# A change to a kernel

A Trainium2 kernel in raw Bass. Each change is traced through the code before it is run; then its result is given, and at the end why.

## The inputs

From the reference program:

~~~python
kernel_name = 'mk_adaln_d1_jaxref_r4_bd4b18'
~~~

The reference program's inputs, by name, type and shape:

~~~text
L0_attn_x: float32 [8, 1024, 256]
L0_attn_A: float32 [256, 256]
L0_attn_B: float32 [256, 256]
L0_attn_C: float32 [256, 256]
L0_attn_gamma: float32 [256]
L0_attn_beta: float32 [256]
L0_ffn_wf: float32 [256, 256]
L0_ffn_uf: float32 [256, 256]
L0_ffn_bf: float32 [256]
L0_ffn_wi: float32 [256, 256]
L0_ffn_ui: float32 [256, 256]
L0_ffn_bi: float32 [256]
L0_ffn_wc: float32 [256, 256]
L0_ffn_uc: float32 [256, 256]
L0_ffn_bc: float32 [256]
L0_ffn_wo: float32 [256, 256]
L0_ffn_uo: float32 [256, 256]
L0_ffn_bo: float32 [256]
L0_ffn_in_c: float32 [256]
L0_c: float32 [8, 256]
L0_wmod: float32 [256, 1536]
~~~

## The kernel

This version passes the check below. Parts that the changes do not touch are left out, as marked.

~~~python
import concourse.bass as bass
from concourse import mybir
from contextlib import ExitStack
class At:
    def __init__(self, i, c):
        self.i, self.c = i, c
    def lin(self, k, c0=0):
        c = k * self.c + c0
        return c if isinstance(self.i, int) else self.i * (2 * k) + c
    def half(self, k, back, c0=0):
        c = k * ((self.c - back) // 2) + c0
        return c if isinstance(self.i, int) else self.i * k + c
def adaln_kernel(nc, x, A, B, C, gamma, beta, wf, uf, bf, wi, ui, bi, wc, uc, bc, wo, uo, bo, in_c, cond, wmod, out):
    f32 = mybir.dt.float32
    f32r = mybir.dt.float32r
    i32 = mybir.dt.int32
    ALU = mybir.AluOpType
    ACT = mybir.ActivationFunctionType
    AX = mybir.AxisListType
    P = 128
    NB, S, D = x.shape
    K = P // NB
    L = S // K
    H = D // P
    SKIP = 18
    PAIRS = L // 2
    SP0 = SKIP // 2
    RP1 = PAIRS - SP0
    W = 2 * D
    EPS = 1e-5
    TOL = 2.0 ** -18
    R1LAG = 5
    UNITS1 = PAIRS + 4
    EARLY = ["B", "A", "C"]
    LATE = ["wf", "wi", "wc", "uf", "ui", "uc", "wo", "uo"]
    FIRST = ["cond", "ca", "x0", "sa", "B", "x1", "A", "x2", "wm1", "x3", "wm2", "x4", "C", "x5"]
    LOADS = {3: ["bias"], 4: ["x6"], 5: ["x7", "wf"], 6: ["wi"], 7: ["wc"], 8: ["uf"], 9: ["ui"], 10: ["uc"],
             11: ["wo"], 12: ["uo"], 26: ["tabs"]}
    PEELED = 18
    RAW = 12
    THREE = 8
    TB = 16
    NT = L // TB
    HT = TB // 2
    POS = TB * K
    ML = 8
    XL = 10
    OL = XL + 9
    NU = NT * NB
    AP = UNITS1 - RP1 - R1LAG
    U0 = AP - 1
    KEPT = RP1 + SP0 - AP
    LATE1 = {28: (0,), 32: (1,), 33: (2, 3), 34: (4, 5), 35: (6, 7)}
    CSEQ = [(0, 0, 0, 7), (0, 0, 2, 7), (0, 1, 0, 8), (0, 0, 4, 8), (0, 0, 6, 8), (0, 1, 2, 9), (0, 1, 4, 10), (0, 1, 6, 11)]
    CSEQ += [(T, j, 2 * q, 8 * T + 4 + 4 * j + q) for T in range(1, NT) for j in range(2) for q in range(4)]
    UNITS2 = NU + XL + 1
    NWX = 11
    LAST = NU - NB
    ON_POOL = (LAST, LAST + 2)
    HELD = NU - 4
    ON_DVE = (LAST + 1, LAST + 3, HELD, HELD + 1, HELD + 2)
    STORES = (LAST + 1, LAST + 3, HELD, LAST, HELD + 1, HELD + 2, LAST + 2)
    TANHS = (LAST + 1, LAST + 3, LAST, HELD, LAST + 2, HELD + 1, HELD + 2)
# ... lines 64 to 67 left out
    h_park = nc.dram_tensor("h_park", [L, P, D], f32, kind="Internal").ap()
    h_park_t = h_park.rearrange("t (b k) d -> b t k d", b=NB)
    rows_d = nc.dram_tensor("rows_d", [NB, 4, D], f32, kind="Internal").ap()
    ctx = ExitStack()
    with ctx:
        def sb(name, shape, dt=f32):
            return ctx.enter_context(nc.sbuf_tensor(name, shape, dt))
        def sem(name):
            return ctx.enter_context(nc.semaphore(name))
# ... lines 77 to 80 left out
        AT = sb("AT", [P, H, D])
        uoT = sb("uoT", [P, H, D])
        SPLIT = ["C", "wf", "wi", "wc", "uf", "ui", "uc", "wo"]
# ... lines 84 to 134 left out
        def htok(p):
            return hin[:, p % 3 if p < THREE else p % 2, :]
# ... lines 137 to 141 left out
        at = RAW * W
        raw = {n: state[:, at + i * W:at + (i + 1) * W].rearrange("p (m d) -> p m d", m=H) for i, n in enumerate(EARLY)}
        at += len(EARLY) * W
        for i, n in enumerate(LATE):
            raw[n] = wx[:, i, :].rearrange("p (m d) -> p m d", m=H)
        rows = wx[0:NB, len(LATE):len(LATE) + 2, :].rearrange("b i (j d) -> b (i j) d", j=2)
# ... lines 148 to 161 left out
        def bank(name):
            return ctx.enter_context(nc.psum_tensor(name, [P, 512], f32))
        psWR, psOF = (ctx.enter_context(nc.psum_tensor(n, [P, 2 * 512], f32)) for n in ("psWR", "psOF"))
# ... lines 165 to 167 left out
        BANK = {"B": psI, "A": psG, "C": psI}
        LBANK = (psG, psI)
# ... lines 170 to 262 left out
        s_U = sem("s_U")
        s_u = sem("s_u")
        s_W = sem("s_W")
        s_wx = sem("s_wx")
# ... lines 267 to 269 left out
        s_cl = sem("s_cl")
        s_Ul = sem("s_Ul")
        s_uz = sem("s_uz")
        s_up = sem("s_up")
        s_ub = sem("s_ub")
# ... lines 275 to 287 left out
        of_middle = [*s_x, *s_tA, *s_tW, *s_h, s_r, s_pre, s_tanh, s_hsh, s_hsl, s_skip, s_C, s_z, s_stA, s_mvA, s_veA, s_rA, s_ngA, s_nA,
                     s_zn, s_xg, s_zg, s_x1, s_stB, s_mvB, s_veB, s_rB, s_ngB, s_nB, s_xn, s_T, s_hi, s_lo, *s_gate,
                     s_f, s_i, s_g, s_fc, s_ig, s_c, s_chi, s_clo, k_diff, k_sum]
        of_end = [s_U, s_u, s_W, s_wx, s_ua, s_ot, s_ob, s_cl, s_Ul, s_uz, s_up, s_ub, s_oz, s_tL, s_fin, s_fp, *s_tG, k_flag, s_apart]
        r_over = sem("r_over")
        r_next = sem("r_next")
        def ranges(cuts, end):
            return list(zip(cuts, cuts[1:] + [end]))
        RUNS1 = ranges([*range(PEELED), *range(RP1, UNITS1)], UNITS1)
        def walk(eng, runs, unit):
            for a, b in runs:
                n = (b - a) // 2
                if n < 2:
                    n = 0
                if n:
                    with eng.Fori(0, n) as i:
                        unit(At(i, a), a)
                        unit(At(i, a + 1), a + 1)
                for c in range(a + 2 * n, b):
                    unit(At(0, c), c)
        def pair1(v, ref, back):
            return v.lin(1, SP0 - back) if ref - back < RP1 else v.lin(1, -RP1 - back)
        def has(ref, first, n):
            return first <= ref < first + n
        def tile1(ref):
            return xpre[ref - 2] if 2 <= ref < 6 else xin[:, ref % 2, :]
        def sums1(q):
            return ((psW, psR), (psO, psF))[q % 2]
        def row(p, off=0, n=W):
            return state[:, bass.ds(p * W + off, n)]
        def xb_of(t, m):
            return state[:, (t // 2) * W + m * D + (t % 2) * P:(t // 2) * W + m * D + (t % 2 + 1) * P]
        def pair_of(t, first):
            return t[:, :, :, first:first + 2, :].rearrange("p m b t k -> p m b (t k)")
        def by_chunk(t):
            return t.rearrange("p (b k) -> p b k", b=NB)
        def by_half(t):
            return t.rearrange("p (m b k) -> p m b k", m=H, b=NB)
        def tiles_of(n):
            b = n % NB
            return state[:, (n // NB) * HT * W:(n // NB + 1) * HT * W].rearrange("p (j b d) -> p j b d", j=2, b=NB)[:, :, b, :]
        def two(t):
            return t.rearrange("p (j d) -> p j d", j=2)
        def both(t):
            return t.rearrange("p (o d) -> p o d", o=1).broadcast_to([P, 2, D])
        def projected(T, j, b=None):
            return 1 + max(c for c, (t, i, first, _) in enumerate(CSEQ) if (t, i) == (T, j) and b in (None, first))
        def gb_of(o):
            i = o - LAST
            if i < 0:
                return tG[:, o % 2, :]
            return hin[:, i // 2, i % 2 * D:(i % 2 + 1) * D] if i < 6 else xin[:, 0, (i - 6) * D:(i - 5) * D]
        def sum_of(o):
            return wx[:, o % NWX, :] if o < HELD else (psC, psO, psW, psR)[o - HELD][:, :]
        def tanh_of(o):
            if o < LAST or o in ON_POOL:
                return wx[:, o % NWX, :]
            return {LAST + 1: psI, LAST + 3: psT}[o][:, :] if o < HELD else sum_of(o)
        def split_of(n, few, state_of):
            if n < NU - 2:
                return few[:, n % 2, :, :]
            i = (n - NU + 2) * H * POS
            return state_of[:, 0].rearrange("p m b t k -> p (m b t k)")[:, i:i + H * POS].rearrange("p (k n) -> p k n", k=H)
        def hi_at(n):
            return split_of(n, hi, hsh)
        def lo_at(n):
            return split_of(n, lo, hsl)
        def part_of(n, i, m):
            banks = ((psF, psF), (psI, psT), (psG, psR))[i] if n == NU - 1 else ((psF, psI, psG)[i],) * H
            return banks[m][:, m * POS:(m + 1) * POS]
        def n_pre(t):
            return 2 * (t - 2 * AP)
        def n_chi(n):
            return n - n // NB + 1
        def apart(eng):
            eng.sem_inc(s_apart, 1)
        def rounds(eng, body, name):
            left = eng.alloc_register("rounds_" + name)
            eng.reg_mov(left, K)
            with eng.Fori(0, left) as r:
                body()
                eng.wait_ge(k_flag, 1)
                eng.reg_mov(left, eng.value_load(again[0:1, 0:1], min_val=0, max_val=K))
                eng.drain().then_inc(r_over, 1)
                eng.wait_ge(r_next, r + 1)
        block = ctx.enter_context(nc.Block())
        @block.sync
        def _(sp):
# ... lines 376 to 404 left out
            def unit1(v, ref):
                if has(ref, 8, PAIRS - 8):
                    sp.wait_ge(a_tmp, v.lin(2, -2))
                    p = pair1(v, ref, 0)
                    sp.dma_start(xin[:, ref % 2, :], x_v[:, bass.ds(p * W, W)]).then_inc(a_x[ref % 2], 16)
                if has(ref, 2, PAIRS):
                    sp.wait_ge(a_h, v.lin(2, -2))
                    p = pair1(v, ref, 2)
                    sp.dma_start(h_park[bass.ds(p * 2, 2), :, :].rearrange("t p d -> p t d"),
                                 two(htok(ref - 2))).then_inc(a_park3[(ref - 2) % 3] if ref - 2 < THREE else a_park[ref % 2], 16)
                for what in LOADS.get(ref, []):
                    load(what)
            def clear(sems):
                for s in sems:
                    sp.sem_clear(s)
            def steps(n, j):
                first = (n // NB) * TB + j * HT
                return slice(first, first + HT)
            def load_h(c):
                T, j, b, _ = CSEQ[c]
                if c >= 3:
                    sp.wait_ge(s_z, c - 2)
                for i in range(2):
                    sp.dma_start(hin[:, c % 3, i * D:(i + 1) * D],
                                 h_park_t[b + i, T * TB + j * HT:T * TB + (j + 1) * HT, :, :]).then_inc(s_h[c % 3], 16)
            def load_x(m):
                if m >= 2:
                    sp.wait_ge(s_x1, m - 1)
                for j in range(2):
                    sp.dma_start(xin[:, m % 2, j * D:(j + 1) * D],
                                 x_t[m % NB, steps(m, j), :, :]).then_inc(s_x[m % 2], 16)
                sp.dma_start(tA[:, m % 2, :],
                             rows_d[m % NB:m % NB + 1, 0:2, :].rearrange("o i d -> o (i d)").broadcast_to([P, W])
                             ).then_inc(s_tA[m % 2], 16)
            def load_w(n):
                if n == 0:
                    sp.wait_ge(q_wobd, 16)
                if n >= 2:
                    sp.wait_ge(s_wx, n - 1)
                sp.dma_start(tW[:, n % 2, :], rows_d[n % NB:n % NB + 1, 3, :].broadcast_to([P, D])).then_inc(s_tW[n % 2], 16)
            def load_g(o):
                if o >= 2:
                    sp.wait_ge(s_ob, o - 1)
                sp.dma_start(tG[:, o % 2, :], rows_d[o % NB:o % NB + 1, 2, :].broadcast_to([P, D])).then_inc(s_tG[o % 2], 16)
            def load_last():
                sp.wait_ge(s_z, len(CSEQ))
                sp.wait_ge(s_x1, NU)
                for i in range(3):
                    sp.dma_start(two(hin[:, i, :]), rows_d[2 * i:2 * i + 2, 2, :].rearrange("(o b) d -> o b d", o=1)
                                 .broadcast_to([P, 2, D])).then_inc(s_tL, 16)
                sp.dma_start(two(xin[:, 0, :]), rows_d[6:8, 2, :].rearrange("(o b) d -> o b d", o=1)
                             .broadcast_to([P, 2, D])).then_inc(s_tL, 16)
            def store(o):
                if o < LAST:
                    sp.wait_ge(s_fin, o + 1)
                elif o in ON_POOL:
                    sp.wait_ge(s_fp, ON_POOL.index(o) + 1)
                else:
                    sp.wait_ge(s_fin, LAST + ON_DVE.index(o) + 1)
                for j in range(2):
                    sp.dma_start(out_t[o % NB, steps(o, j), :, :],
                                 tiles_of(o)[:, j, :]).then_inc(s_out, 16)
            def unit2(u):
                if u == U0:
# ... lines 469 to 474 left out
                    load_h(4)
                for c, (_, _, _, at) in enumerate(CSEQ):
                    if c >= 5 and at == u + 2:
                        load_h(c)
# ... lines 479 to 499 left out
            with sp.Fori(0, left) as r:
# ... lines 501 to 512 left out
                for o in STORES:
                    store(o)
                for j, done, n in ((0, s_fin, LAST + len(ON_DVE) + 1), (1, s_fp, len(ON_POOL) + 1)):
                    sp.wait_ge(done, n)
                    sp.dma_start(out_t[(NU - 1) % NB, steps(NU - 1, j), :, :], tiles_of(NU - 1)[:, j, :]).then_inc(s_out, 16)
# ... lines 518 to 525 left out
        def _(pool):
# ... lines 527 to 536 left out
            def unit1(v, ref):
                if has(ref, 1, PAIRS):
                    pool.wait_ge(a_mv, v.lin(2))
                    pool.tensor_tensor(ve[:, :], mv[:, :, 1], epst[:, :], ALU.add).then_inc(a_ve, 1)
                    pool.wait_ge(a_ve, v.lin(1))
                    pool.tensor_tensor(rstd[:, :], ve[:, :], mhalf[:, :], ALU.pow).then_inc(a_rstd, 1)
                    if ref == 1:
                        pool.wait_ge(q_tab, 2)
                    for tt in range(2):
                        pool.wait_ge(a_sc, v.lin(2, tt - 1))
                        h = htok(ref - 1)[:, tt * D:(tt + 1) * D]
                        pool.tensor_tensor(h, h, sa, ALU.add).then_inc(a_h, 1)
            def low(p):
                if p == AP:
                    pool.wait_ge(s_hsl, AP)
                pool.wait_ge(s_hsh, p + 1)
                j, t = p // 4 % 2, p % 4 * 2
                pool.tensor_tensor(pair_of(hsl[:, j], t), pair_of(hs, 2 * p % 4), pair_of(hsh[:, j], t).bitcast(f32),
                                   ALU.subtract).then_inc(s_hsl, 1)
            def xg_of(m):
                pool.wait_ge(s_x[m % 2], 32 * (m // 2 + 1))
                pool.wait_ge(s_tA[m % 2], 16 * (m // 2 + 1))
                xg = two(xin[:, m % 2, :])
                pool.tensor_tensor(xg, xg, both(tA[:, m % 2, D:W]), ALU.add).then_inc(s_xg, 1)
            def unit2(u):
                m, o = u - ML, u - OL
# ... lines 563 to 565 left out
                if norm:
                    pool.wait_ge(s_mvA, 2 * m + 2)
                    pool.tensor_tensor(veA[:, :], mvA[:, :, 1], epst[:, :], ALU.add).then_inc(s_veA, 1)
                    pool.wait_ge(s_veA, m + 1)
                    pool.wait_ge(s_zn, 2 * m)
# ... lines 571 to 592 left out
                if has(o + 1, 0, LAST):
# ... lines 594 to 597 left out
                    pool.wait_ge(s_wx, o + 2)
                    pool.wait_ge(s_u, (o + 1) // NB + 1)
                    t = wx[:, (o + 1) % NWX, :]
                    pool.tensor_tensor(t, t, uvec[:, :], ALU.add).then_inc(s_ua, 1)
                if norm:
                    pool.wait_ge(s_mvB, 2 * m + 2)
                    pool.tensor_tensor(veB[:, :], mvB[:, :, 1], epst[:, :], ALU.add).then_inc(s_veB, 1)
                    pool.wait_ge(s_veB, m + 1)
                    pool.wait_ge(s_xn, 2 * m)
# ... lines 607 to 612 left out
            def last_outputs():
                pool.wait_ge(s_u, NT + 1)
                for o in ON_POOL:
                    pool.tensor_tensor(sum_of(o), sum_of(o), uvec[:, :], ALU.add).then_inc(s_up, 1)
                pool.wait_ge(s_tL, 16 * 4)
                for i, o in enumerate(ON_POOL):
                    t = two(tanh_of(o))
                    pool.wait_ge(s_ot, LAST + TANHS.index(o) + 1)
                    pool.tensor_tensor(t, t, both(gb_of(o)), ALU.mult).then_inc(s_ob, 1)
                    pool.wait_ge(s_ob, LAST + i + 1)
                    pool.tensor_tensor(tiles_of(o), t, tiles_of(o), ALU.add).then_inc(s_fp, 1)
                t = wx[:, (NU - 1) % NWX, D:W]
                pool.wait_ge(s_ot, LAST + len(TANHS) + 1)
                pool.tensor_tensor(t, t, gb_of(NU - 1), ALU.mult).then_inc(s_ob, 1)
                pool.wait_ge(s_ob, LAST + len(ON_POOL) + 1)
                pool.tensor_tensor(tiles_of(NU - 1)[:, 1, :], t, tiles_of(NU - 1)[:, 1, :], ALU.add).then_inc(s_fp, 1)
            def body():
                walk(pool, RUNS1, unit1)
                for u in range(U0, UNITS2):
                    unit2(u)
                last_outputs()
            rounds(pool, body, "pool")
        @block.scalar
        def _(act):
# ... lines 637 to 639 left out
            def weight(name):
                act.wait_ge(q_wT, EARLY.index(name) + 1)
                src = BANK[name][:, :].rearrange("p (k d) -> p k d", k=H)
                dst = whi[name] if name in whi else AT
                act.activation(dst[:, :, :], src, ACT.Copy).then_inc(q_whi, 1)
            def late(i):
                act.wait_ge(q_lT, i + 1)
                dst = whi[LATE[i]] if LATE[i] in whi else uoT
                act.activation(dst[:, :, :], LBANK[i % 2][:, :].rearrange("p (k d) -> p k d", k=H), ACT.Copy).then_inc(q_lhi, 1)
            def prepare():
                act.wait_ge(q_cond, 16)
                act.activation(csig, cn, ACT.Sigmoid).then_inc(q_sig, 1)
            def tanhs(v, tt):
                for m in range(H):
                    act.wait_ge(a_r, v.lin(4, -4 * R1LAG + 2 * tt + m + 1))
                    act.activation(hs[:, m, :, tt, :], by_chunk(sums1(v.c - R1LAG)[m][:, tt * P:(tt + 1) * P]), ACT.Tanh).then_inc(a_tanh, 1)
            def starts():
                for m in range(H):
                    act.activation(hs[:, m, :, 3, 1:K], by_chunk(sums1(RP1 - 1)[m][:, P:2 * P])[:, :, 0:K - 1], ACT.Tanh).then_inc(a_start, 1)
# ... lines 659 to 704 left out
            def summed(t):
                if t == 1:
                    act.wait_ge(a_end, 3)
                if t >= 4:
                    act.wait_ge(s_hsl, (t - 4) // 2 + 1)
                for m in range(H):
                    act.wait_ge(s_r, 2 * t + m + 1)
                    act.activation(hs[:, m, :, t % 4, :], by_chunk(sums1(RP1 + t // 2)[m][:, t % 2 * P:(t % 2 + 1) * P]), ACT.Tanh).then_inc(s_tanh, 1)
            def step(t):
                act.wait_ge(s_hsl, (t - 4) // 2 + 1)
                if t < 2 * XL:
                    for m in range(H):
                        act.wait_ge(s_pre, n_pre(t) + m + 1)
                        act.activation(hs[:, m, :, t % 4, :], by_chunk(pre[:, m * P:(m + 1) * P]), ACT.Tanh).then_inc(s_tanh, 1)
                else:
                    act.wait_ge(s_pre, n_pre(t) + 2)
                    act.activation(hs[:, :, :, t % 4, :], by_half(pre[:, :]), ACT.Tanh).then_inc(s_tanh, H)
            def high(p):
                act.wait_ge(s_tanh, 4 * p + 4)
                if p >= 8:
                    act.wait_ge(s_C, projected(p // 8 - 1, p // 4 % 2))
                j, t = p // 4 % 2, p % 4 * 2
                act.activation(pair_of(hsh[:, j], t), pair_of(hs, 2 * p % 4), ACT.Copy).then_inc(s_hsh, 1)
            def normal(dst, m, nm, rstd, done):
                for j in range(2):
                    act.activation(dst[:, j * D:(j + 1) * D], tiles_of(m)[:, j, :], ACT.Identity, bias=nm[:, j:j + 1],
                                   scale=rstd[:, j:j + 1]).then_inc(done, 1)
            def xn_of(m):
                act.wait_ge(s_nB, m + 1)
                act.wait_ge(s_T, m)
                normal(xn2, m, nmB, rstdB, s_xn)
            def ngA_of(m):
                act.wait_ge(s_mvA, 2 * m + 2)
                act.wait_ge(s_nA, m)
                act.activation(ngA[:, :], mvA[:, :, 0], ACT.Copy, scale=-1.0).then_inc(s_ngA, 1)
            def ng_of(m):
                act.wait_ge(s_mvB, 2 * m + 2)
                act.wait_ge(s_nB, m)
                act.activation(ngB[:, :], mvB[:, :, 0], ACT.Copy, scale=-1.0).then_inc(s_ngB, 1)
            def hi_of(n):
                act.wait_ge(s_T, n + 1)
                if n == 0:
                    act.wait_ge(q_cb, 2)
                if n >= NU - 2:
                    act.wait_ge(s_C, len(CSEQ))
                elif n >= 2:
                    act.wait_ge(s_W, n - 1)
                for k in range(H):
                    act.activation(hi_at(n)[:, k, :], psT[:, k * POS:(k + 1) * POS], ACT.Copy,
                                   scale=cb1T[:, k, n % NB:n % NB + 1]).then_inc(s_hi, 1)
            def gate(n, i):
                dst, src, fn, done = ((psF[:, :], psF, ACT.Sigmoid, s_f), (psI[:, :], psI, ACT.Sigmoid, s_i),
                                      (gg[:, :, :].rearrange("p m n -> p (m n)"), psG, ACT.Tanh, s_g))[i]
                act.wait_ge(s_gate[i], n + 1)
                for m in range(H):
                    act.activation(dst[:, m * POS:(m + 1) * POS], src[:, m * POS:(m + 1) * POS], fn,
                                   bias=biasT[:, i, m, n % NB:n % NB + 1]).then_inc(done, 1)
            def tanh_wx(o):
                act.wait_ge(s_ua, o + 1)
                act.activation(wx[:, o % NWX, :], wx[:, o % NWX, :], ACT.Tanh).then_inc(s_ot, 1)
            def last_gate(i, m):
                n, t = NU - 1, part_of(NU - 1, i, m)
                act.wait_ge(s_gate[i], n + 1 + m)
                act.activation(t if i == 1 else gg[:, m, :], t, ACT.Sigmoid if i == 1 else ACT.Tanh,
                               bias=biasT[:, i, m, n % NB:n % NB + 1]).then_inc(s_i if i == 1 else s_g, 1)
            def unit2(u):
                rec = has(u, AP, PAIRS - AP)
                m, n, o = u - ML, u - XL, u - OL
                if u == ML + 1:
                    ng_of(0)
                if rec:
                    step(2 * u)
                if n == 0:
                    act.wait_ge(q_bias0, 1)
                    gate(n, 0)
                if u == ML + 1:
                    xn_of(0)
                    high(ML)
                    ngA_of(1)
                if u == ML + 2:
                    ngA_of(2)
                if has(m - 1, 1, NU - 1):
                    xn_of(m - 1)
                if has(n - 1, 0, NU) and (n - 1) % NB < NB - 1:
                    act.wait_ge(s_c, n)
                    act.activation(chi[:, :, :], cst[:, :, :], ACT.Copy).then_inc(s_chi, 1)
                if has(o, 0, LAST - 1):
                    tanh_wx(o)
                if u == ML + 1:
                    step(2 * u + 1)
                    hi_of(0)
                if u == ML + 2:
                    step(2 * u + 1)
                if has(m, 0, NU):
                    if m not in (1, 2):
                        ngA_of(m)
                    act.wait_ge(s_nA, m + 1)
                    act.wait_ge(s_x1, m)
                    normal(zn, m, nmA, rstdA, s_zn)
                if rec and u not in (ML + 1, ML + 2):
                    step(2 * u + 1)
                if u == ML:
                    for i, src in enumerate((psW[0:NB, :], psI[0:NB, 0:D])):
                        act.wait_ge(q_gb, 3 + i)
                        act.activation(shr[:, 2 * i:2 * i + 2 - i, :], src.rearrange("b (i d) -> b i d", d=D), ACT.Copy).then_inc(q_shr, 1)
                if has(n + 1, 1, NU - 1):
                    hi_of(n + 1)
                if rec and u != ML:
                    high(u)
                if has(n, NB, LAST) and n % NB == 0:
                    g = n // NB - 1
                    act.wait_ge(s_U, g + 1)
                    act.wait_ge(s_ua, NB * g)
                    act.activation(uvec[:, :], psO[:, :], ACT.Copy).then_inc(s_u, 1)
                if has(n, 0, NU):
                    if n > 0:
                        act.wait_ge(s_c, n)
                        gate(n, 0)
                    if n < NU - 1:
                        gate(n, 1)
                        gate(n, 2)
                    else:
                        last_gate(1, 0)
                        tanh_wx(LAST - 1)
                        last_gate(2, 0)
                        last_gate(1, 1)
                        last_gate(2, 1)
                if has(m, 1, NU - 1):
                    ng_of(m)
            def last_outputs():
                act.wait_ge(s_ua, LAST)
                for j, src in enumerate((psF, psG)):
                    act.wait_ge(s_Ul, j + 1)
                    act.activation(uvec[:, j * D:(j + 1) * D], src[:, 0:D], ACT.Copy).then_inc(s_u, 1)
                for i, o in enumerate(TANHS):
                    if o in ON_POOL:
                        act.wait_ge(s_up, ON_POOL.index(o) + 1)
                    elif o < HELD:
                        act.wait_ge(s_uz, ON_DVE.index(o) + 1)
                    else:
                        act.wait_ge(s_ub, o - HELD + 1)
                    act.activation(tanh_of(o), tanh_of(o), ACT.Tanh).then_inc(s_ot, 1)
                act.wait_ge(s_ub, 4)
                act.activation(wx[:, (NU - 1) % NWX, D:W], psR[:, D:W], ACT.Tanh).then_inc(s_ot, 1)
                act.activation(psR[:, 0:D], psR[:, 0:D], ACT.Tanh).then_inc(s_ot, 1)
                act.wait_ge(s_fin, LAST + 1)
                for s in of_middle[0:len(of_middle) // 2]:
                    act.sem_clear(s)
            def body():
                prepare()
                walk(act, RUNS1, unit1)
                for u in range(U0, UNITS2):
                    unit2(u)
                last_outputs()
            rounds(act, body, "act")
        @block.vector
        def _(dve):
            dve.wait_ge(q_ident, 7)
            def halfw(t, tt):
                return t[:, tt * D:(tt + 1) * D]
            def prepare():
                dve.wait_ge(q_sig, 1)
                dve.tensor_tensor(csig, cn, csig, ALU.mult).then_inc(q_silu, 1)
                dve.wait_ge(q_scTp, 1)
                dve.tensor_copy(scE, psR[:, 0:H * NB].rearrange("p (k b o) -> p k b o", k=H, o=1)
                                .broadcast_to([P, H, NB, K])).then_inc(q_scT, 1)
                dve.tensor_copy(scT, psR[:, 0:H * NB].rearrange("p (k b) -> p k b", k=H)).then_inc(q_scT, 1)
                dve.wait_ge(a_x[0], 16)
                for tt in range(2):
                    dve.bn_stats(st[:, tt, :], halfw(xin[:, 0, :], tt)).then_inc(a_stats, 1)
                dve.wait_ge(a_stats, 2)
                apart(dve)
                for tt in range(2):
                    dve.bn_aggr(mv[:, tt, :], st[:, tt, :]).then_inc(a_mv, 1)
                dve.wait_ge(q_mod, 1)
                dve.tensor_scalar(ca1, psC[:, D:W], 1.0, None, ALU.add).then_inc(q_tab, 1)
                dve.wait_ge(q_tab, 1)
            def weight_low(i, name):
                dve.wait_ge(q_whi, EARLY.index(name) + 1)
                dve.tensor_tensor(wlo[name][:, :, :], BANK[name][:, :].rearrange("p (k d) -> p k d", k=H),
                                  whi[name][:, :, :].bitcast(f32), ALU.subtract).then_inc(q_wlo, 1)
            def split_tables():
                dve.wait_ge(q_bias, 16 * 7)
                dve.wait_ge(q_cb, 2)
                dve.tensor_copy(c0z[:, :, 0], c0[:, :]).then_inc(q_sbc, 1)
                dve.tensor_copy(sbT_hi[:, :, :], sbT[:, :, :]).then_inc(q_sbc, 1)
                dve.wait_ge(q_sbc, 1)
                dve.tensor_copy(c0z_hi[:, :, :], c0z[:, :, :]).then_inc(q_sbc, 1)
                dve.wait_ge(q_sbc, 2)
                dve.tensor_tensor(sbT_lo[:, :, :], sbT[:, :, :], sbT_hi[:, :, :].bitcast(f32), ALU.subtract).then_inc(q_sbc, 1)
                dve.wait_ge(q_sbc, 3)
                dve.tensor_tensor(c0z_lo[:, :, :], c0z[:, :, :], c0z_hi[:, :, :].bitcast(f32), ALU.subtract).then_inc(q_sbc, 1)
            def tables(i):
                g = i % 2
                given, sign, size = mods[:, 3 * g, :], signs[:, g, :], sizes[:, g, :]
                if i == 0:
                    dve.wait_ge(q_col, 2)
                elif i == 8:
                    dve.wait_ge(q_bias, 16 * 7)
                if i >= 2:
                    dve.wait_ge(q_colt, min(i - 1, 7))
                if i < 2:
                    dve.tensor_scalar(sign, given, 0.0, 2.0, ALU.is_ge, ALU.mult).then_inc(q_colt, 1)
                elif i < 4:
                    dve.scalar_tensor_tensor(size, sign, -1.0, given, ALU.add, ALU.mult).then_inc(q_colt, 1)
                elif i < 6:
                    dve.tensor_scalar(size, size, 0.25, None, ALU.max).then_inc(q_colt, 1)
                elif i < 8:
                    dve.scalar_tensor_tensor((size, rows[:, 2, :])[g], sign, -1.0, size, ALU.add, ALU.mult).then_inc(q_colt, 1)
                else:
                    dve.tensor_tensor(rows[:, g, :], sizes[:, 0, :], (gamma_b, beta_b)[g], ALU.mult).then_inc(q_colt, 1)
            def late(i):
                if LATE[i] not in wlo:
                    return
                dve.wait_ge(q_lhi, i + 1)
                dve.tensor_tensor(wlo[LATE[i]][:, :, :], LBANK[i % 2][:, :].rearrange("p (k d) -> p k d", k=H),
                                  whi[LATE[i]][:, :, :].bitcast(f32), ALU.subtract).then_inc(q_llo, 1)
            def unit1(v, ref):
# ... lines 923 to 925 left out
                def count(tt):
                    if has(ref, 1, PAIRS - 1):
                        if tt == 0:
                            if 2 <= ref < 6:
                                dve.wait_ge(a_xp[ref - 2], 16)
                            else:
                                dve.wait_ge(a_x[ref % 2], v.half(16, 0, 16 if ref < 2 else -16))
                            dve.wait_ge(a_mv, v.lin(2))
                            apart(dve)
                        dve.bn_stats(st[:, tt, :], halfw(tile1(ref), tt)).then_inc(a_stats, 1)
# ... lines 936 to 945 left out
                if norm:
# ... lines 947 to 954 left out
                    elif pair >= THREE:
                        dve.wait_ge(a_park[(ref - 1) % 2], v.half(16, 1, -8 * THREE))
                    for tt in range(2):
                        dve.wait_ge(a_mv, v.lin(2, tt - 1))
# ... lines 959 to 980 left out
                if ref == 9:
                    dve.wait_ge(q_rowT, 1)
                    dve.tensor_scalar(cb1T[:, :, :], psG[:, 0:H * NB].rearrange("p (m b) -> p m b", m=H), 1.0, None, ALU.add).then_inc(q_cb, 1)
                    dve.tensor_copy(sbT[:, :, :], psG[:, H * NB:2 * H * NB].rearrange("p (m b) -> p m b", m=H)).then_inc(q_cb, 1)
            def low(p):
                dve.wait_ge(s_hsh, p + 1)
                j, t = p // 4 % 2, p % 4 * 2
                dve.tensor_tensor(pair_of(hsl[:, j], t), pair_of(hs, 2 * p % 4), pair_of(hsh[:, j], t).bitcast(f32),
                                  ALU.subtract).then_inc(s_hsl, 1)
            def boundary():
                dve.wait_ge(a_tanh, 4 * RP1)
                dve.tensor_copy(by_half(h_end[:, :]), hs[:, :, :, 1, :]).then_inc(a_end, 1)
            def step(t):
                xb = state[:, (t // 2) * W:(t // 2 + 1) * W].rearrange("p (m t n) -> p m t n", m=H, t=2)[:, :, t % 2, :]
                if t < 2 * XL:
                    for m in range(H):
                        dve.wait_ge(s_r, 2 * t + m + 1)
                        dve.tensor_tensor(pre[:, m * P:(m + 1) * P], (psR, psF)[m][:, 0:P], xb[:, m, :], ALU.add).then_inc(s_pre, 1)
                else:
                    dve.wait_ge(s_r, 2 * t + 2)
                    dve.tensor_tensor(pre[:, :].rearrange("p (m n) -> p m n", m=H),
                                      psR[:, 0:D].rearrange("p (m n) -> p m n", m=H), xb, ALU.add).then_inc(s_pre, H)
            def z_of(c):
                T, j, b, _ = CSEQ[c]
                dve.wait_ge(s_C, c + 1)
                dve.wait_ge(s_h[c % 3], 32 * (c // 3 + 1))
                z = state[:, T * HT * W + (j * NB + b) * D:T * HT * W + (j * NB + b + 2) * D]
                dve.tensor_tensor(z, (psC, psO)[c % 2][:, :], hin[:, c % 3, :], ALU.add).then_inc(s_z, 1)
            def z_stats(c):
                T, j, b, _ = CSEQ[c]
                z = state[:, T * HT * W + (j * NB + b) * D:T * HT * W + (j * NB + b + 2) * D]
                dve.wait_ge(s_z, c + 1)
                apart(dve)
                for i in range(2):
                    dve.bn_stats(stA[:, T % 2, 2 * (b + i) + j, :], halfw(z, i)).then_inc(s_stA, 1)
            def projected_tiles(c):
                z_of(c)
                z_stats(c)
            def mean_var(m):
                dve.wait_ge(s_stA, 2 * max(projected(m // NB, j, m % NB // 2 * 2) for j in range(2)))
                dve.wait_ge(s_nA, m)
                apart(dve)
                for j in range(2):
                    dve.bn_aggr(mvA[:, j, :], stA[:, m // NB % 2, 2 * (m % NB) + j, :]).then_inc(s_mvA, 1)
            def row_stats(m):
                dve.wait_ge(s_x1, m + 1)
                apart(dve)
                for j in range(2):
                    dve.bn_stats(stB[:, j, :], tiles_of(m)[:, j, :]).then_inc(s_stB, 1)
                dve.wait_ge(s_stB, 2 * m + 2)
                dve.wait_ge(s_nB, m)
                apart(dve)
                for j in range(2):
                    dve.bn_aggr(mvB[:, j, :], stB[:, j, :]).then_inc(s_mvB, 1)
            def kept_part(n):
                dve.wait_ge(s_f, 2 * n + 2)
                prev = cst[:, :, :]
                if n % NB == 0:
                    prev = c0[:, :].rearrange("p (m o) -> p m o", o=1).broadcast_to([P, H, POS])
                dve.tensor_tensor(gf[:, :, :], psF[:, :].rearrange("p (m n) -> p m n", m=H), prev, ALU.mult).then_inc(s_fc, 1)
            def summed_x(n):
                dve.wait_ge(s_W, n + 1)
                dve.wait_ge(s_tW[n % 2], 16 * (n // 2 + 1))
                dve.tensor_tensor(two(sum_of(n)), two(psW[:, :]), both(tW[:, n % 2, :]), ALU.add).then_inc(s_wx, 1)
            def scaled_rows(m):
                dve.wait_ge(s_zg, m + 1)
                dve.tensor_tensor(tiles_of(m), two(zn[:, :]), two(xin[:, m % 2, :]), ALU.add).then_inc(s_x1, 1)
            def unit2(u):
                rec = has(u, AP, PAIRS - AP)
# ... lines 1050 to 1060 left out
                elif has(n - 1, 0, NU):
# ... lines 1062 to 1069 left out
                    else:
                        dve.wait_ge(s_chi, n_chi(n - 2))
                    dve.tensor_tensor(cst[:, :, :], i2, gf[:, :, :], ALU.add).then_inc(s_c, 1)
                    if u <= PAIRS:
                        summed_x(n - 1)
# ... lines 1075 to 1099 left out
                if u == PAIRS + 7:
                    dve.wait_ge(k_sum, 1)
                    dve.tensor_scalar(miss[:, :], psR[0:1, 0:1], P * D - 0.5, float(K), ALU.is_lt, ALU.mult).then_inc(k_diff, 1)
                    dve.wait_ge(k_diff, 5)
                    dve.tensor_copy(again[:, :], miss[:, :]).then_inc(k_flag, 1)
                if rec and u != ML + 1:
                    step(2 * u + 1)
                if u == ML - 1:
                    projected_tiles(here[1])
                if u == SP0:
                    dve.wait_ge(s_tanh, 4 * SP0)
                    dve.tensor_copy(by_half(h_skip[:, :]), hs[:, :, :, (SKIP - 1) % 4, :]).then_inc(s_skip, 1)
                if u == ML:
                    scaled_rows(0)
                    row_stats(0)
                    step(2 * u + 2)
                    projected_tiles(here[2])
                if u == ML + 1:
                    dve.wait_ge(q_gb, 1)
                    dve.tensor_tensor(rows[:, 3, :], psG[0:NB, 0:D], bo_b, ALU.add).then_inc(q_wobr, 1)
                if has(n + 1, 0, NU):
                    dve.wait_ge(s_hi, 2 * n + 4)
                    for k in range(H):
                        dve.scalar_tensor_tensor(lo_at(n + 1)[:, k, :], psT[:, k * POS:(k + 1) * POS],
                                                 cb1T[:, k, (n + 1) % NB:(n + 1) % NB + 1],
                                                 hi_at(n + 1)[:, k, :].bitcast(f32), ALU.mult, ALU.subtract).then_inc(s_lo, 1)
                if u == XL - 1:
                    dve.wait_ge(q_shc, 1)
                    dve.tensor_tensor(biasT[:, :, :, :], psI[:, D:D + 3 * H * NB].rearrange("p (n m b) -> p n m b", n=3, m=H),
                                      bias[:, :, :].rearrange("p n (m o) -> p n m o", o=1).broadcast_to([P, 3, H, NB]),
                                      ALU.add).then_inc(q_bias0, 1)
                if u == XL - 1:
                    step(2 * u + 2)
                if n == 0:
                    kept_part(n)
                if has(m, 1, NU - 1):
                    scaled_rows(m)
                if has(m, 1, NU - 1) and not rec:
                    kept_part(n)
                    row_stats(m)
                if has(o, 0, LAST):
                    dve.wait_ge(s_ob, o + 1)
                    dve.tensor_tensor(tiles_of(o), two(wx[:, o % NWX, :]), tiles_of(o), ALU.add).then_inc(s_fin, 1)
                if has(m, 1, NU - 1) and rec:
                    row_stats(m)
                if has(n, 0, NU):
                    if n > 0 and (rec or m >= NU):
                        kept_part(n)
                    if n < HELD and not rec:
                        summed_x(n)
                    elif HELD <= n < NU - 1:
                        if n == HELD:
                            dve.wait_ge(s_z, len(CSEQ))
                        elif n == HELD + 1:
                            dve.wait_ge(s_u, NT - 1)
                        else:
                            dve.wait_ge(s_wx, HELD)
                        dve.wait_ge(s_tW[n % 2], 16 * (n // 2 + 1))
                        dve.tensor_copy(two(sum_of(n)), both(tW[:, n % 2, :])).then_inc(s_wx, 1)
            def last_state():
                for m in range(H):
                    dve.wait_ge(s_i, 2 * NU - 1 + m)
                    dve.wait_ge(s_g, 2 * NU - 1 + m)
                    i2 = part_of(NU - 1, 1, m)
                    dve.tensor_tensor(i2, i2, gg[:, m, :], ALU.mult).then_inc(s_ig, 1)
                    dve.wait_ge(s_fc, NU)
                    dve.wait_ge(s_ig, NU + m)
                    dve.wait_ge(s_chi, n_chi(NU - 2))
                    dve.tensor_tensor(cst[:, m, :], i2, gf[:, m, :], ALU.add).then_inc(s_cl, 1)
            def last_outputs():
                for o in ON_DVE[0:2]:
                    for j, u in enumerate((psF, psG)):
                        dve.wait_ge(s_u, NT + j)
                        half = slice(j * D, (j + 1) * D)
                        last = dve.tensor_tensor(tanh_of(o)[:, half], u[:, 0:D], sum_of(o)[:, half], ALU.add)
                    last.then_inc(s_uz, 1)
                dve.wait_ge(s_tL, 16 * 4)
                for i, o in enumerate(ON_DVE):
                    t = two(tanh_of(o))
                    dve.wait_ge(s_ot, LAST + TANHS.index(o) + 1)
                    dve.tensor_tensor(t, t, both(gb_of(o)), ALU.mult).then_inc(s_oz, 1)
                    dve.wait_ge(s_oz, i + 1)
                    dve.tensor_tensor(tiles_of(o), t, tiles_of(o), ALU.add).then_inc(s_fin, 1)
                t = psR[:, 0:D]
                dve.wait_ge(s_ot, LAST + len(TANHS) + 2)
                dve.tensor_tensor(t, t, gb_of(NU - 1), ALU.mult).then_inc(s_oz, 1)
                dve.wait_ge(s_oz, len(ON_DVE) + 1)
                dve.tensor_tensor(tiles_of(NU - 1)[:, 0, :], t, tiles_of(NU - 1)[:, 0, :], ALU.add).then_inc(s_fin, 1)
            def body():
                prepare()
                dve.tensor_copy(hs[:, :, :, 1, :], by_half(h_skip[:, :])).then_inc(a_end, 1)
                dve.memset(hs[:, :, :, 3, 0:1], 0.0).then_inc(a_end, 1)
                walk(dve, RUNS1, unit1)
                low(AP - 1)
                dve.wait_ge(a_xb, KEPT)
                for u in range(U0, UNITS2):
                    unit2(u)
                last_outputs()
            rounds(dve, body, "dve")
        @block.tensor
        def _(pe):
            pe.wait_ge(q_ident, 7)
            def busy():
                for _ in range(2):
                    pe.matmul(psT[:, 0:D], scE[:, 0, :, :].rearrange("p b n -> p (b n)"), wm[0][:, 0, 0:D], start=True, stop=True)
            def table(what, ps, first):
                pe.wait_ge(q_wm[what], 16)
                for k in range(H):
                    last = pe.matmul(ps, scE[:, k, :, :].rearrange("p b n -> p (b n)"), wm[0][:, k, first:first + D],
                                     start=(k == 0), stop=(k == H - 1))
                last.then_inc(q_mod, 1)
            def batch_rows(j):
                pe.wait_ge(q_wm[f"wm{j}"], 16)
                pe.wait_ge(q_scT, 2)
                for k in range(H):
                    last = pe.matmul((psF, psO)[j - 1][0:NB, :], scT[:, k, :], wm[j][:, k, :], start=(k == 0), stop=(k == H - 1))
                last.then_inc(q_mod, 1)
            def batch_columns():
                pe.wait_ge(q_col, 2)
                pe.wait_ge(q_whi, 2)
                for i in range(2):
                    for m in range(H):
                        at = (i * H + m) * NB
                        last = pe.transpose(psG[:, at:at + NB], mods[:, 2 - i, m * P:(m + 1) * P], ident[0:NB, 0:NB])
                last.then_inc(q_rowT, 1)
            def transposes(bank, name):
                pe.wait_ge(q_w[name], 16)
                for k in range(H):
                    for m in range(H):
                        ins = pe.transpose(bank[:, k * D + m * P:k * D + (m + 1) * P],
                                           raw[name][:, m, k * P:(k + 1) * P], ident[:, :])
                return ins
            def weight(name):
                if name == "C":
                    pe.wait_ge(q_whi, 1)
                    pe.wait_ge(q_wlo, 1)
                transposes(BANK[name], name).then_inc(q_wT, 1)
            def late(i):
                if i == 0:
                    pe.wait_ge(q_cb, 2)
                elif i == 1:
                    pe.wait_ge(q_whi, len(EARLY))
                    pe.wait_ge(q_wlo, 2)
                else:
                    pe.wait_ge(q_lhi, i - 1)
                    pe.wait_ge(q_llo, i - 1)
                transposes(LBANK[i % 2], LATE[i]).then_inc(q_lT, 1)
            def prepare():
                pe.wait_ge(q_silu, 1)
                for k in range(H):
                    last = pe.transpose(psR[:, k * NB:(k + 1) * NB], csig[:, k * P:(k + 1) * P], ident[0:NB, 0:NB])
                last.then_inc(q_scTp, 1)
                pe.wait_ge(q_scT, 1)
                table("ca", psC[:, D:W], D)
                table("sa", psO[:, 0:D], 0)
                weight("B")
                busy()
                weight("A")
            def recur1(v, tt, first):
                if tt == 0:
                    pe.wait_ge(a_xb, v.lin(1, 1 - R1LAG))
                for m in range(H):
                    for k in range(H):
                        if m == 0 and not first:
                            pe.wait_ge(a_tanh, v.lin(4, -4 * R1LAG + 2 * tt - 1 + k))
                        ins = pe.matmul(sums1(v.c - R1LAG)[m][:, tt * P:(tt + 1) * P], AT[:, k, m * P:(m + 1) * P],
                                        hs[:, k, :, 1 - tt, :], start=False, stop=(k == H - 1), skip_group_check=True)
                    ins.then_inc(a_r, 1)
# ... lines 1268 to 1326 left out
            def summed(t):
                for m in range(H):
                    for k in range(H):
                        if m == 0 and t == 0:
                            pe.wait_ge(a_start, 1 + k)
                        elif m == 0:
                            pe.wait_ge(s_tanh, 2 * t - 1 + k)
                        ins = pe.matmul(sums1(RP1 + t // 2)[m][:, t % 2 * P:(t % 2 + 1) * P], AT[:, k, m * P:(m + 1) * P],
                                        hs[:, k, :, (t - 1) % 4, :], start=False, stop=(k == H - 1), skip_group_check=True)
                    ins.then_inc(s_r, 1)
# ... lines 1337 to 1353 left out
            def project(c, first=0, end=2):
# ... lines 1355 to 1362 left out
                if c % 2 and c >= 15:
                    pe.wait_ge(s_u, (c - 15) // 8 + 1)
                for i in range(first, end):
                    n = 0
# ... lines 1367 to 1375 left out
            def split3(parts, name, xhi, xlo, starts, stop, low, only=None):
                for m in range(H) if only is None else (only,):
                    n = 0
                    for k in range(H):
                        for w, xx in ((whi, xhi), (whi, xlo), (wlo, xhi)):
                            n += 1
                            if n == 2 and m == 0:
                                pe.wait_ge(*low)
                            last = pe.matmul(parts[m], w[name][:, k, m * P:(m + 1) * P], xx[:, k, :],
                                             start=(n == 1 and m <= starts), stop=(stop and n == 3 * H and m == H - 1),
                                             skip_group_check=True)
                return last
# ... lines 1388 to 1404 left out
            def gate_c(n, i, only=None):
                if i == 0:
                    pe.wait_ge(s_chi, n_chi(n - 1))
                split3([part_of(n, i, m) for m in range(H)], ("uf", "ui", "uc")[i], chi[:, :, :], clo[:, :, :], -1, True,
                       (s_clo, n_chi(n - 1)), only).then_inc(s_gate[i], 1)
            def tokens(m):
                pe.wait_ge(s_xn, 2 * m + 2)
                if m > 0:
                    pe.wait_ge(s_hi, 2 * m)
                    pe.wait_ge(s_lo, 2 * m)
                for k in range(H):
                    for j in range(2):
                        last = pe.transpose(psT[:, k * POS + j * P:k * POS + (j + 1) * P],
                                            xn2[:, j * D + k * P:j * D + (k + 1) * P], ident[:, :])
                last.then_inc(s_T, 1)
            def times_wo(n):
# ... lines 1421 to 1424 left out
                else:
                    if n < NU - 1:
                        pe.wait_ge(s_wx, n + 1)
                    ps = sum_of(n)
                for j in range(2):
                    c = 0
# ... lines 1431 to 1438 left out
            def times_uo(g):
                pe.wait_ge(s_c, NB * (g + 1))
                pe.wait_ge(s_z, min(8 * g + 14, 8 * NT))
                for j in range(2):
                    for k in range(H):
                        last = pe.matmul(psO[:, j * D:(j + 1) * D], cst[:, k, j * P:(j + 1) * P], uoT[:, k, :],
                                         start=(k == 0 and j == 0), stop=(k == H - 1), skip_group_check=True)
                last.then_inc(s_U, 1)
            def shift_wo():
                pe.wait_ge(q_lhi, len(LATE))
                pe.wait_ge(q_llo, len(LATE) - 1)
                pe.wait_ge(q_sbc, 5)
                n = 0
                for k in range(H):
                    for s, w in ((sbT_hi, whi), (sbT_hi, wlo), (sbT_lo, whi)):
                        n += 1
                        last = pe.matmul(psG[0:NB, 0:D], s[:, k, :], w["wo"][:, k, :], start=(n == 1), stop=(n == 3 * H))
                last.then_inc(q_gb, 1)
            def shift_row(i):
                ps = (psW[0:NB, 0:D], psW[0:NB, D:W], psI[0:NB, 0:D])[i]
                n = 0
                for name, shi, slo in ((("wf", "wi", "wc")[i], sbT_hi, sbT_lo), (("uf", "ui", "uc")[i], c0z_hi, c0z_lo)):
                    for k in range(H):
                        for w, few in ((whi, shi), (whi, slo), (wlo, shi)):
                            n += 1
                            last = pe.matmul(ps, few[:, k, :], w[name][:, k, :], start=(n == 1), stop=(n == 12))
                last.then_inc(q_gb, 1)
            def shift_columns():
                pe.wait_ge(q_shr, 2)
                for i in range(3):
                    for m in range(H):
                        at = D + (i * H + m) * NB
                        last = pe.transpose(psI[:, at:at + NB], shr[:, i, m * P:(m + 1) * P], ident[0:NB, 0:NB])
                last.then_inc(q_shc, 1)
# ... lines 1473 to 1536 left out
            def add_u(o):
                for j in range(2):
                    if o == HELD:
                        pe.wait_ge(s_u, NT + j)
                    last = pe.matmul(sum_of(o)[:, j * D:(j + 1) * D], ident[:, :], uvec[:, j * D:(j + 1) * D],
                                     start=False, stop=True, skip_group_check=True)
                last.then_inc(s_ub, 1)
            def last_outputs():
                for k in range(H):
                    pe.wait_ge(s_cl, k + 1)
                    for j, dst in enumerate((psF, psG)):
                        last = pe.matmul(dst[:, 0:D], cst[:, k, j * P:(j + 1) * P], uoT[:, k, :],
                                         start=(k == 0), stop=(k == H - 1), skip_group_check=True)
                        if k == H - 1:
                            last.then_inc(s_Ul, 1)
                times_wo(HELD)
                add_u(HELD)
                times_wo(HELD + 1)
                add_u(HELD + 1)
                times_wo(HELD + 2)
                add_u(HELD + 2)
                for j in range(2):
                    pe.matmul(psR[:, j * D:(j + 1) * D], ident[:, :], tW[:, (NU - 1) % 2, :], start=(j == 0), stop=False,
                              skip_group_check=True)
                times_wo(NU - 1)
                add_u(NU - 1)
            def body():
                prepare()
                walk(pe, RUNS1, unit1)
                for u in range(U0, UNITS2):
                    unit2(u)
                last_outputs()
            rounds(pe, body, "pe")
_INS = ["L0_attn_x", "L0_attn_A", "L0_attn_B", "L0_attn_C", "L0_attn_gamma", "L0_attn_beta",
        "L0_ffn_wf", "L0_ffn_uf", "L0_ffn_bf", "L0_ffn_wi", "L0_ffn_ui", "L0_ffn_bi", "L0_ffn_wc", "L0_ffn_uc",
        "L0_ffn_bc", "L0_ffn_wo", "L0_ffn_uo", "L0_ffn_bo", "L0_ffn_in_c", "L0_c", "L0_wmod"]
def kernel(**inputs):
# ... lines 1574 to 1579 left out
    for name in _INS:
        a = _np.ascontiguousarray(inputs[name])
        arrays[f"in_{name}_dram"] = a
        args.append(nc.dram_tensor(f"in_{name}_dram", a.shape, _mybir.dt.from_np(a.dtype), kind="ExternalInput").ap())
    shape = inputs["L0_attn_x"].shape
    args.append(nc.dram_tensor("out_0_dram", shape, _mybir.dt.float32, kind="ExternalOutput").ap())
# ... lines 1586 to 1589 left out
~~~

## The check

Each version is built for the chip and then run in the instruction-level simulator with its race detector on. The run must end, and the outputs must be finite and agree with the reference within bounds. A version can fail by a data race, a semaphore race, a deadlock, NaN or inf, wrong values, a read of memory that it has not written, or a refusal by the build. The simulator fills memory that was never written with NaN and refuses most reads of bytes that still belong to an earlier tile.

## Change 1, to the kernel above

~~~diff
--- before.py
+++ after.py
@@ -835,12 +835,13 @@
                 act.wait_ge(s_ua, LAST)
                 for j, src in enumerate((psF, psG)):
                     act.wait_ge(s_Ul, j + 1)
+                    act.wait_ge(s_uz, j + 1)
                     act.activation(uvec[:, j * D:(j + 1) * D], src[:, 0:D], ACT.Copy).then_inc(s_u, 1)
                 for i, o in enumerate(TANHS):
                     if o in ON_POOL:
                         act.wait_ge(s_up, ON_POOL.index(o) + 1)
                     elif o < HELD:
-                        act.wait_ge(s_uz, ON_DVE.index(o) + 1)
+                        act.wait_ge(s_uz, 2 * ON_DVE.index(o) + 2)
                     else:
                         act.wait_ge(s_ub, o - HELD + 1)
                     act.activation(tanh_of(o), tanh_of(o), ACT.Tanh).then_inc(s_ot, 1)
@@ -1167,12 +1168,14 @@
                     dve.wait_ge(s_chi, n_chi(NU - 2))
                     dve.tensor_tensor(cst[:, m, :], i2, gf[:, m, :], ALU.add).then_inc(s_cl, 1)
             def last_outputs():
-                for o in ON_DVE[0:2]:
+                for i, o in enumerate(ON_DVE[0:2]):
                     for j, u in enumerate((psF, psG)):
-                        dve.wait_ge(s_u, NT + j)
+                        if i == 0:
+                            dve.wait_ge(s_Ul, j + 1)
+                        else:
+                            dve.wait_ge(s_u, NT + j)
                         half = slice(j * D, (j + 1) * D)
-                        last = dve.tensor_tensor(tanh_of(o)[:, half], u[:, 0:D], sum_of(o)[:, half], ALU.add)
-                    last.then_inc(s_uz, 1)
+                        dve.tensor_tensor(tanh_of(o)[:, half], u[:, 0:D], sum_of(o)[:, half], ALU.add).then_inc(s_uz, 1)
                 dve.wait_ge(s_tL, 16 * 4)
                 for i, o in enumerate(ON_DVE):
                     t = two(tanh_of(o))
~~~

### Trace

1. The hunks in order.
 (a) ACT `last_outputs`: the copies of `psF` and `psG` into `uvec` gain `act.wait_ge(s_uz, j + 1)`.
 (b) ACT: the tanh wait for the two PSUM sums becomes `2 * ON_DVE.index(o) + 2`.
 (c) DVE `last_outputs`: the first output (i = 0) waits on `s_Ul` instead of `s_u`. The second keeps `s_u`. Every half-width add now increments `s_uz`, where one increment per output stood before.
 Buffers touched: `psF`, `psG`, `psI`, `psT`, `wx`, `uvec`. Semaphores: `s_uz`, `s_Ul`, `s_u`.

2. Numbers. The loads of `rows_d[6:8]` as the last pair give NB = 8, and two halves per weight give H = 2, D = 256, W = 512. So LAST = NU-8, HELD = LAST+4, `ON_DVE[0:2]` = (LAST+1, LAST+3), and `s_u` before the tail: `has(n, NB, LAST) and n % NB == 0` fires for n = 8, 16, ..., LAST, giving NT-1 increments. The two tail copies bring it to NT and NT+1, which agrees with `NT + j`.

3. Can hunk (a) close a cycle with hunk (c)? By hand:
 - PE: at k = 1, j = 0 it increments `s_Ul` to 1 after the last `psF` matmul. At k = 1, j = 1 it reaches 2 after `psG`. Both follow `s_cl` >= 2 and no tail wait on `s_u` or `s_uz`.
 - DVE i=0, j=0: `s_Ul` >= 1, reads `psF`, `s_uz` = 1. i=0, j=1: `s_Ul` >= 2, reads `psG`, `s_uz` = 2.
 - ACT j=0: `s_Ul` >= 1, `s_uz` >= 1, copies, `s_u` = NT. ACT j=1: `s_Ul` >= 2, `s_uz` >= 2, copies, `s_u` = NT+1.
 - DVE i=1: `s_u` >= NT, `s_uz` = 3; `s_u` >= NT+1, `s_uz` = 4.
 Each wait is fed by an instruction earlier in this list, so the new waits form no circle.

4. Must DVE wait on ACT's tail before it reaches `last_outputs`? Its last final add is for o = LAST-1 at u = OL+LAST-1 = NU+XL, under `dve.wait_ge(s_ob, o + 1)`. That needs Pool's multiply and ACT's `tanh_wx(LAST - 1)`, which ACT issues in `unit2` beside `last_gate`, before its `last_outputs`. Pool's latest unit-loop wait on `s_u` is (LAST-1)//8+1 = NT-1, already met by the unit-loop copies. DVE's own `dve.wait_ge(s_u, NT - 1)` is met likewise. Nothing before the tail asks for NT.

5. The bank conflicts. Reading PSUM from ACT and DVE in one bank and quadrant at the same time is a collision even for two reads, as the Trainium skill's PSUM page says, so each pair is checked.
 - `psF`: DVE i=0 reads, then ACT reads after `s_uz` >= 1, then DVE i=1 reads after `s_u` >= NT. Serial.
 - `psG`: DVE i=0 reads, ACT reads after `s_uz` >= 2, DVE i=1 reads after `s_u` >= NT+1. Serial.
 - In overlap: ACT on `psF` with DVE on `psG` and `psI`; ACT on `psG` with DVE i=1 on `psF` and `psT`; PE finishing `psG` with DVE i=0 on `psF`. `psF` is half of `psOF`, each half 512 fp32, one bank; the others are `bank(...)` tensors of their own. Distinct banks throughout.

6. DVE i=0 now writes `psI` earlier than before. Who could still hold `psI`? The last gate's input part lies there: `(psI, psT)` for i = 1. PE wrote it before `s_gate`, ACT's `last_gate(1, 0)` sigmoid incremented `s_i`, and DVE's `last_state` waits for `s_i` at 2*NU-1 and 2*NU. DVE's own last reads of it are the adds into `cst`, incremented on `s_cl`. PE waits `s_cl` >= 2 before the matmul that raises `s_Ul` to 1, and DVE waits for that. So even DVE's own write-after-read passes through a completion, and `dve.wait_ge(s_Ul, j + 1)` closes this. For `psT`, i=1 retains the older `s_u` wait.

7. Does dropping the `s_u` wait at i=0 lose the order behind `sum_of(LAST+1)`? That is `wx[:, o % NWX, :]`, written by DVE's own `summed_x(LAST+1)`, and the VectorE page warns that a same-engine read needs a completion wait. At n = HELD+2 = NU-2, below NU-1, the else branch runs `dve.wait_ge(s_wx, HELD)`. HELD increments cover indices 0 to LAST+3, the in-order queue completing them in sequence. Both operands are therefore landed long before. Pool adds `uvec` in place only to the slots of LAST and LAST+2, and ACT's `tanh_wx` stops at LAST-1; with 11 slots none aliases LAST+1.

8. Is the data in `psF` right at `s_Ul` >= 1? The increment rides on the k = 1 matmul itself, `stop=True`, so the sum of both k is there. ACT's copy merely moved it to `uvec`, and DVE always read `u[:, 0:D]` from PSUM. Values are unchanged. Each add has one PSUM tensor input and one SBUF input, and an fp32 PSUM output; legal for VectorE.

9. The count in hunk (b). LAST+1 has index 0: wait 2, both halves of `psI` done. LAST+3 has index 1: wait 4, both halves of `psT` done. Four increments in all, all from DVE in order, so no wait can be met by a different increment. The earlier tail gave one increment per output; every printed consumer of `s_uz` has been converted. The removed name `last` has no later use in that function, and reusing `i` in the following loop rebinds it freshly.

10. Who else relies on the time of `s_u` = NT? Pool waits `s_u` >= NT+1, PE's `add_u(HELD)` waits NT + j. Both only come later. PE's next work, `times_wo(HELD)`, targets `sum_of(HELD)` = `psC`, not a bank DVE i=0 uses. `uvec` is rewritten by ACT behind `act.wait_ge(s_ua, LAST)` as before.

11. Clears. `s_uz` and `s_Ul` are in `of_end`; the clear itself is left out. DVE's new `s_Ul` wait precedes its tail `s_fin` increments and `r_over` in program order, and ACT's `s_uz` waits precede its own. The printed ACT clear covers only the first half of `of_middle`, which holds neither. Whether the unseen clear comes after `r_over` is not shown, though nothing printed puts it sooner.

12. Parts of `times_wo` and `unit2` are left out; no verdict is drawn from them. The riskiest new access is DVE's early read of `psF` and write of `psI`. The first is ordered by `dve.wait_ge(s_Ul, j + 1)` against PE and by `act.wait_ge(s_uz, j + 1)` against ACT; the second by the `s_cl` to `s_Ul` chain. No fault stands, so the forecast is that the version should pass.

Verdict before the run: it passes the check (chance of passing: 93 in 100).

### Result

The version passed the check.

## Why change 1 passed

A near version failed with a data race:

~~~text
PsumBankConflict: PSUM bank conflict (core 0): Activation READ(psOF) and the earlier DVE READ(psOF) both use PSUM bank 3, partitions 0-31, and nothing orders them: the earlier instruction is DVE instruction #893 and engine Activation is only synchronized with DVE instructions through #891.
Prior Instruction I-6002 : DVE TensorTensor wait:S[s_Ul]>=1 out=[dt.float32@psI_set:[[512, 128], [1, 256]]] in=[dt.float32@psOF_set+512:[[1024, 128], [1, 256]], dt.float32@wx_set+1536:[[5632, 128], [1, 256]]] op=AluOpType.add 
[cut]
~~~

From that version to this one:

~~~diff
--- before.py
+++ after.py
@@ -836,4 +836,5 @@
                 for j, src in enumerate((psF, psG)):
                     act.wait_ge(s_Ul, j + 1)
+                    act.wait_ge(s_uz, j + 1)
                     act.activation(uvec[:, j * D:(j + 1) * D], src[:, 0:D], ACT.Copy).then_inc(s_u, 1)
                 for i, o in enumerate(TANHS):
@@ -841,5 +842,5 @@
                         act.wait_ge(s_up, ON_POOL.index(o) + 1)
                     elif o < HELD:
-                        act.wait_ge(s_uz, ON_DVE.index(o) + 1)
+                        act.wait_ge(s_uz, 2 * ON_DVE.index(o) + 2)
                     else:
                         act.wait_ge(s_ub, o - HELD + 1)
@@ -1168,10 +1169,12 @@
                     dve.tensor_tensor(cst[:, m, :], i2, gf[:, m, :], ALU.add).then_inc(s_cl, 1)
             def last_outputs():
-                for o in ON_DVE[0:2]:
+                for i, o in enumerate(ON_DVE[0:2]):
                     for j, u in enumerate((psF, psG)):
-                        dve.wait_ge(s_Ul, j + 1)
+                        if i == 0:
+                            dve.wait_ge(s_Ul, j + 1)
+                        else:
+                            dve.wait_ge(s_u, NT + j)
                         half = slice(j * D, (j + 1) * D)
-                        last = dve.tensor_tensor(tanh_of(o)[:, half], u[:, 0:D], sum_of(o)[:, half], ALU.add)
-                    last.then_inc(s_uz, 1)
+                        dve.tensor_tensor(tanh_of(o)[:, half], u[:, 0:D], sum_of(o)[:, half], ALU.add).then_inc(s_uz, 1)
                 dve.wait_ge(s_tL, 16 * 4)
                 for i, o in enumerate(ON_DVE):
~~~

The change lets VectorE start the first half-adds at `dve.wait_ge(s_Ul, j + 1)`, the very event that ScalarE's `uvec` copy also waits for. Both instructions read `psF`, then `psG`, so the danger is two engines reading one bank at once.

The near version did just that. Its message names a DVE TensorTensor waiting `S[s_Ul]>=1`, reading `psOF_set+512` (that is `psF`) and writing `psI_set`: the first half-add. The unordered Activation READ of psOF is likely the `psF` copy, whose name the cut text omits.

Three edits close it. `.then_inc(s_uz, 1)` moves onto every half-add, and `act.wait_ge(s_uz, j + 1)` holds each copy until VectorE's first-output add has finished reading the same bank. For the second output VectorE waits `s_u` at `NT + j`, so its reads follow the copies. The tanh counts become 2 and 4 to match four increments. No cycle forms, since the i = 0 adds need only `s_Ul`.

In the passing kernel before the change, `dve.wait_ge(s_u, NT + j)` on both outputs put every VectorE read after the copy. The deciding rule comes from the PSUM skill page, which counts reads against reads as a collision, and the message enforces it.

The trace in hindsight. Step 5 decided it: it asked about read against read in `psF` and `psG` and closed each pair by `s_uz` or `s_u`. Step 3's order shows no cycle.

Step 7 is false in "with 11 slots none aliases LAST+1": index LAST-10 is eleven lower, so it uses the same `wx` slot, and `tanh_wx` does reach it. It is also false that Pool adds `uvec` in place "only to the slots of LAST and LAST+2": Pool's `unit2` does so for every index below LAST, LAST-10 included. The message's offset 1536 is slot 3, used by 25 and 14 if NT is 4. The conclusion stands for the changed read, because output LAST-10 is finished by VectorE in its unit loop, before the tail.

Step 11 left the unseen clear open; the pass settles it for the simulator. Chip behaviour is not run.

To carry over. When a wait is moved earlier so that two engines are released by the same semaphore, check whether both touch one PSUM bank and quadrant, reads included, and order them by completion counts that match the new number of increments.
